# Number of closing adjacency loads processed in two column parts in a raw Bass graph-attention kernel with residual layer norm

A Trainium2 kernel in raw Bass, reviewed for correctness before it was run.

## The reference

~~~python
import numpy as np
import jax
import jax.numpy as jnp
def _softmax(x, axis=-1):
    return jax.nn.softmax(x, axis=axis)
def _gelu(x):
    return jax.nn.gelu(x, approximate=True)
def _silu(x):
    return jax.nn.silu(x)
def _sigmoid(x):
    return jax.nn.sigmoid(x)
def _layernorm(x, axis=-1, eps=1e-05):
    m = jnp.mean(x, axis=axis, keepdims=True)
    v = jnp.var(x, axis=axis, keepdims=True)
    return (x - m) / jnp.sqrt(v + eps)
def _scatter_add(tgt, idx, src, axis=0):
    return tgt.at[idx].add(src)
def _segment_sum(src, seg, n):
    return jax.ops.segment_sum(src, seg, n)
kernel_name = 'mk_adj_resnorm_d1_adj_r2_81a51c'
def setup_inputs(seed: int=0):
    np.random.seed(seed)
    _w = jnp.asarray
    def _rec_inputs():
        import jax
        import jax.numpy as jnp
        _gk = jax.random.key(seed)
        x = -0.006082 + 1.001 * jax.random.normal(jax.random.fold_in(_gk, 1), (4096, 64), jnp.float32)
        _w = (1.0 + jnp.arange(4096, dtype=jnp.float32)) ** (-0.5)
        _w = _w / _w.mean()
        _pij = jnp.clip(0.00195312 * _w[:, None] * _w[None, :], 0.0, 1.0)
        _a = jax.random.uniform(jax.random.fold_in(_gk, 2), (4096, 4096)) < _pij
        adj = _a.astype(jnp.int32)
        return (x, adj)
    x, adj = _rec_inputs()
    def _L0_gnn_setup():
        import jax, jax.numpy as jnp
        import numpy as np
        ALPHA = 0.2
        NEG_INF = -9000000000000000.0
        key = jax.random.key(seed)
        k1, k2, k3, k4 = jax.random.split(key, 4)
        N, F_IN, F_OUT = (512, 64, 64)
        h = jax.random.normal(k1, (N, F_IN), dtype=jnp.float32)
        adj = jax.random.randint(k2, (N, N), 0, 2, dtype=jnp.int32)
        lim_W = 1.414 * np.sqrt(6.0 / (F_IN + F_OUT))
        W = jax.random.uniform(k3, (F_IN, F_OUT), minval=-lim_W, maxval=lim_W, dtype=jnp.float32)
        lim_a = 1.414 * np.sqrt(6.0 / (2 * F_OUT + 1))
        a = jax.random.uniform(k4, (2 * F_OUT, 1), minval=-lim_a, maxval=lim_a, dtype=jnp.float32)
        return {'h': h, 'adj': adj, 'W': W, 'a': a}
    _L0_gnn_all = _L0_gnn_setup()
    _L0_gnn_in = {k: v for k, v in _L0_gnn_all.items() if k in ('W', 'a')}
    del _L0_gnn_all
    return {'x': x, 'adj': adj, 'L0_gnn_W': _L0_gnn_in['W'], 'L0_gnn_a': _L0_gnn_in['a']}
def reference(x, adj, L0_gnn_W, L0_gnn_a):
    import jax
    import jax.numpy as jnp
    def _L0_gnn_ref(h, adj, W, a):
        import jax, jax.numpy as jnp
        import numpy as np
        ALPHA = 0.2
        NEG_INF = -9000000000000000.0
        F_OUT = W.shape[1]
        Wh = h @ W
        a1, a2 = (a[:F_OUT, 0], a[F_OUT:, 0])
        e = (Wh @ a1)[:, None] + (Wh @ a2)[None, :]
        e = jax.nn.leaky_relu(e, negative_slope=ALPHA)
        scores = jnp.where(adj > 0, e, jnp.float32(NEG_INF))
        attention = jax.nn.softmax(scores, axis=1)
        h_prime = attention @ Wh
        return jax.nn.elu(h_prime)
    x = _layernorm(x + _L0_gnn_ref(x, adj, L0_gnn_W, L0_gnn_a), axis=-1)
    return x
_drawn_inputs = setup_inputs
def setup_inputs(seed=0):
    import zlib
    import numpy as np
    out = dict(_drawn_inputs(seed))
    spreads = {}
    factors = {}
    for name, (base, spread) in spreads.items():
        noise = np.random.default_rng([zlib.crc32(name.encode()), seed]).standard_normal(out[name].shape)
        drawn = base * np.exp(spread * noise) if base else spread * noise
        out[name] = jnp.asarray(drawn.astype(out[name].dtype))
    for name, factor in factors.items():
        out[name] = (out[name] * factor).astype(out[name].dtype)
    return out
~~~

## The kernel before

This version passed the check below.

~~~python
import concourse.bass as bass
from concourse import mybir
from contextlib import ExitStack
F32 = mybir.dt.float32
BF16 = mybir.dt.bfloat16
I32 = mybir.dt.int32
ALU = mybir.AluOpType
ACT = mybir.ActivationFunctionType
AX_X = mybir.AxisListType.X
P = 128
SLOPE = 0.2
EPS = 1e-5
BLOCKS = 2
SQUARE = 32
QUARTERS = P // SQUARE
BANK = 512
BLOCK = QUARTERS * BANK
TILES = BLOCK // P
PART_TILES = (8, 8)
PARTS = len(PART_TILES)
RING = 8
MASKS = 4
PROBS = 4
SETS = ((0, 1, 2), (3, 4, 5))
SPARE = (6, 7)
HEAD = 2 * RING
WARM = (4, 2)
AHEAD = 2
LAST = 4
OWN = 4
F_AT = (2, 3, 7, 8)
R_AT = (6, 7, 11, 12)
CAP_AT = (7, 8, 12, 13)
SUM_WH_AT = 14
EPILOGUE_AT = ((3, 4, 9, 10, 11, 12, 17), (5, 6, 13, 14, 15, 16, 21))
EXP_AT = (8, 10)
SQ_AT = (16, 20)
STORE_AT = (22, 26)
def gat_layer(nc, xt, xn, weights_in, adj, out):
    D = 64
    N = 2 * xt.shape[1]
    LOADS = adj.shape[1]
    JT = LOADS
    JH = JT // 2
    V = D + SQUARE
    FC = N // BANK
    F_BANKS = (0, 1, 2, 3) + SPARE * 2
    WH_BANKS = (4, 5)
    CONSTS = 4
    SMALL = 3
    assert 2 * D == P and 2 * SQUARE == D and N == BLOCKS * BLOCK and FC == len(F_BANKS)
    assert LOADS % RING == 0 and RING % MASKS == 0 and RING % PROBS == 0 and LOADS > HEAD
    assert sum(PART_TILES) == TILES and PARTS == 2
    with ExitStack() as ctx:
        def sb(name, shape, dt=F32):
            return ctx.enter_context(nc.sbuf_tensor(name, shape, dt))
        def sem(name):
            return ctx.enter_context(nc.semaphore(name))
        xt_s = sb("xt_s", [P, N // 2])
        xn_s = sb("xn_s", [P, N // P * D])
        weights_s = sb("weights_s", [P, 2 * D + P + 2])
        w_s = (weights_s[:, 0:D], weights_s[:, D:2 * D])
        wt_s = weights_s[0:D, 2 * D:2 * D + P]
        a_s = weights_s[0:D, 2 * D + P:2 * D + P + 2]
        half_ones = sb("half_ones", [P, 2, P])
        wa1 = sb("wa1", [P, 2, P])
        wa2 = sb("wa2", [P, 2, SQUARE])
        x_sum = sb("x_sum", [P, 1])
        x_sums = sb("x_sums", [P, P])
        ones = sb("ones", [P, P])
        heads = sb("heads", [P, QUARTERS])
        g_edge = sb("g_edge", [P, 2])
        g_heads = sb("g_heads", [P, 2, QUARTERS])
        g_max = sb("g_max", [P, 1])
        bias_q = sb("bias_q", [P, 1])
        bias_f = sb("bias_f", [P, 1])
        gt = sb("gt", [P, JT, SQUARE])
        q = sb("q", [P, JT])
        v = sb("v", [P, JT, V])
        r = sb("r", [P, N])
        mean_wh = sb("mean_wh", [P, D])
        exp_wh = sb("exp_wh", [P, D])
        edgeless_elu = sb("edgeless_elu", [P, D])
        ring = sb("ring", [P, RING, BLOCK], I32)
        mask = sb("mask", [P, MASKS, BLOCK], BF16)
        probs = sb("probs", [P, PROBS, BLOCK])
        early_h = sb("early_h", [P, PART_TILES[-1], D])
        early_den = sb("early_den", [P, PART_TILES[-1], SQUARE])
        def by_part(name, *cols):
            return [sb(f"{name}{p}", [P, tiles, *cols]) for p, tiles in enumerate(PART_TILES)]
        h_s = by_part("h_s", D)
        den_s = by_part("den_s", SQUARE)
        iso = by_part("iso")
        den = by_part("den")
        rden = by_part("rden")
        xe_s = by_part("xe_s", D)
        exp_s = by_part("exp_s", D)
        res_s = by_part("res_s", D)
        row_sum = by_part("row_sum")
        mean = by_part("mean")
        cent_s = by_part("cent_s", D)
        sq_s = by_part("sq_s", D)
        sq_sum = by_part("sq_sum")
        var = by_part("var")
        minus_half = sb("minus_half", [P, TILES])
        rstd = by_part("rstd")
        ps = ctx.enter_context(nc.psum_tensor("ps", [P, 8, BANK], F32))
        w_landed = sem("w_landed")
        xt_landed = [sem(f"xt_landed{w}") for w in range(2)]
        xn_landed = sem("xn_landed")
        adj_landed = [sem(f"adj_landed{s}") for s in range(RING)]
        first_landed = [sem(f"first_landed{c}") for c in range(1, QUARTERS)]
        consts_ready = sem("consts_ready")
        ones_ready = sem("ones_ready")
        heads_ready = sem("heads_ready")
        wa_ready = sem("wa_ready")
        wa2_ready = sem("wa2_ready")
        wa1_ready = sem("wa1_ready")
        g_ready = sem("g_ready")
        gt_ready = sem("gt_ready")
        wh_ready = sem("wh_ready")
        wh_turned = sem("wh_turned")
        edge_ready = sem("edge_ready")
        g_heads_ready = sem("g_heads_ready")
        g_heads_spread = sem("g_heads_spread")
        g_max_ready = sem("g_max_ready")
        biases_ready = sem("biases_ready")
        q_ready = sem("q_ready")
        v_den_ready = sem("v_den_ready")
        v_ready = sem("v_ready")
        v_rest_ready = sem("v_rest_ready")
        f_ready = sem("f_ready")
        r_exp = sem("r_exp")
        r_ready = sem("r_ready")
        x_sum_ready = sem("x_sum_ready")
        x_sums_ready = sem("x_sums_ready")
        sum_wh_summed = sem("sum_wh_summed")
        mean_wh_ready = sem("mean_wh_ready")
        exp_wh_ready = sem("exp_wh_ready")
        edgeless_steps = sem("edgeless_steps")
        xn_lowered = sem("xn_lowered")
        mask_ready = sem("mask_ready")
        probs_ready = sem("probs_ready")
        probs_used = sem("probs_used")
        early_turned = sem("early_turned")
        late_added = sem("late_added")
        dve_epi = [sem(f"dve_epi{p}") for p in range(PARTS)]
        pool_epi = [sem(f"pool_epi{p}") for p in range(PARTS)]
        h_exp_ready = [sem(f"h_exp_ready{p}") for p in range(PARTS)]
        sq_ready = [sem(f"sq_ready{p}") for p in range(PARTS)]
        y_ready = [sem(f"y_ready{p}") for p in range(PARTS)]
        y_stored = [sem(f"y_stored{p}") for p in range(PARTS)]
        TURN_DEN, ISO, DEN, RDEN, TURN_LOW, TURN_HIGH, H, X_EXP, RES, ROW_SUM, MEAN, CENT, SQ_SUM, VAR = range(1, 15)
        DVE_STEPS = VAR
        ISO_ELU, XE, RSTD = range(1, 4)
        POOL_STEPS = RSTD
        TOTAL = BLOCKS * LOADS
        LAST_FROM = TOTAL - LAST
        def last_parts():
            return [(LAST_FROM + p * LAST + i, LAST_FROM + i, p) for p in range(PARTS) for i in range(LAST)]
        LATE = (BLOCKS - 1, PARTS - 1)
        def through(n):
            return n + QUARTERS
        def part_cols(p):
            at = sum(PART_TILES[:p]) * SQUARE
            return slice(at, at + PART_TILES[p] * SQUARE)
        def part_of_load(buf, slot, p):
            return buf[:, slot, :].rearrange("p (c n) -> p c n", n=BANK)[:, :, part_cols(p)]
        def flat(buf, p):
            return buf[p][:, :, :].rearrange("p t d -> p (t d)")
        def over_cols(per_tile):
            return per_tile.unsqueeze(2).to_broadcast([P, per_tile.shape[1], D])
        def x_cols(b, p):
            at = (b * TILES + sum(PART_TILES[:p])) * D
            return slice(at, at + PART_TILES[p] * D)
        adj_all = adj.rearrange("b n p i -> (b n) p i")
        adj_by_row = adj.rearrange("b n p i -> p (b n) i")
        block = ctx.enter_context(nc.Block())
        @block.sync
        def _(sp):
            sp.dma_start(weights_s[:, :], weights_in).then_inc(w_landed, 16)
            for w in range(2):
                cols = slice(w * N // 4, (w + 1) * N // 4)
                sp.dma_start(xt_s[:, cols], xt[:, cols]).then_inc(xt_landed[w], 16)
            for c in range(QUARTERS):
                cols = slice(c * BANK, (c + 1) * BANK)
                sp.dma_start(ring[:, 0, cols], adj[0, 0, :, cols])\
                  .then_inc(first_landed[c - 1] if c else adj_landed[0], 16)
            for k in range(1, RING):
                sp.dma_start(ring[:, k, :], adj[0, k]).then_inc(adj_landed[k], 16)
            sp.dma_start(xn_s[:, :], xn).then_inc(xn_landed, 16)
            with sp.Fori(1, LAST_FROM // RING) as turn:
                for k in range(RING):
                    sp.wait_ge(mask_ready, through((turn - 1) * RING + k))
                    sp.dma_start(ring[:, k, :], adj_all[turn * RING + k]).then_inc(adj_landed[k], 16)
            for n in range(LAST_FROM // RING * RING, LAST_FROM):
                sp.wait_ge(mask_ready, through(n - RING))
                sp.dma_start(ring[:, n % RING, :], adj_all[n]).then_inc(adj_landed[n % RING], 16)
            for n, load, p in last_parts():
                sp.wait_ge(mask_ready, through(n - RING))
                sp.dma_start(part_of_load(ring, n % RING, p), part_of_load(adj_by_row, load, p))\
                  .then_inc(adj_landed[n % RING], 16)
        @block.gpsimd
        def _(pool):
            pool.memset(ones[:, :], 1.0).then_inc(ones_ready, 1)
            pool.memset(half_ones[:, :, :], 0.0).then_inc(consts_ready, 1)
            pool.memset(minus_half[:, :], -0.5).then_inc(consts_ready, 1)
            pool.wait_ge(consts_ready, 2)
            pool.memset(half_ones[0:D, 0, :], 1.0).then_inc(consts_ready, 1)
            pool.wait_ge(consts_ready, 3)
            pool.memset(half_ones[D:P, 1, :], 1.0).then_inc(consts_ready, 1)
            pool.wait_ge(consts_ready, CONSTS)
            pool.wait_ge(ones_ready, 1)
            pool.affine_select(out=heads[:, :], in_=ones[:, 0:QUARTERS], compare_op=ALU.is_equal, fill=0.0, base=0,
                               pattern=[[-SQUARE, QUARTERS]], channel_multiplier=1).then_inc(heads_ready, 1)
            for half, tiles in enumerate((slice(OWN, JH), slice(JH, JT))):
                pool.wait_ge(v_den_ready, half + 1)
                pool.wait_ge(wh_turned, 2 * half + 2)
                pool.tensor_tensor(v[:, tiles, 0:D], v[:, tiles, 0:D],
                                   v[:, tiles, D:D + 1].to_broadcast([P, tiles.stop - tiles.start, D]),
                                   ALU.mult).then_inc(v_rest_ready, 1)
            def extend_x(b, p):
                if b:
                    pool.wait_ge(dve_epi[p], (b - 1) * DVE_STEPS + X_EXP)
                pool.wait_ge(dve_epi[p], b * DVE_STEPS + ISO)
                pool.tensor_tensor(xe_s[p][:, :, :], edgeless_elu[:, :].unsqueeze(1).to_broadcast([P, PART_TILES[p], D]),
                                   over_cols(iso[p][:, :]), ALU.mult).then_inc(pool_epi[p], 1)
                pool.wait_ge(pool_epi[p], b * POOL_STEPS + ISO_ELU)
                pool.tensor_tensor(flat(xe_s, p), flat(xe_s, p), xn_s[:, x_cols(b, p)], ALU.add)\
                    .then_inc(pool_epi[p], 1)
            def invert_deviation(b, p):
                pool.wait_ge(dve_epi[p], b * DVE_STEPS + VAR)
                pool.tensor_tensor(rstd[p][:, :], var[p][:, :], minus_half[:, 0:PART_TILES[p]], ALU.pow).then_inc(pool_epi[p], 1)
            def scale_rows(b, p):
                pool.wait_ge(pool_epi[p], b * POOL_STEPS + RSTD)
                pool.tensor_tensor(cent_s[p][:, :, :], cent_s[p][:, :, :], over_cols(rstd[p][:, :]), ALU.mult)\
                    .then_inc(y_ready[p], 1)
            pool.wait_ge(edgeless_steps, 2)
            pool.wait_ge(xn_lowered, 1)
            for b in range(BLOCKS):
                for p in range(PARTS):
                    extend_x(b, p)
                for p in range(PARTS):
                    invert_deviation(b, p)
                    if b < BLOCKS - 1:
                        scale_rows(b, p)
        @block.scalar
        def _(act):
            def make_mask(n, slot, landed, slot_used):
                act.wait_ge(adj_landed[slot], 16 * landed)
                if slot_used:
                    act.wait_ge(probs_ready, through(n - MASKS))
                act.activation(mask[:, slot % MASKS, :], ring[:, slot, :], ACT.Relu).then_inc(mask_ready, 1)
            def make_first_mask(c):
                act.wait_ge(first_landed[c - 1] if c else adj_landed[0], 16)
                cols = slice(c * BANK, (c + 1) * BANK)
                act.activation(mask[:, 0, cols], ring[:, 0, cols], ACT.Relu).then_inc(mask_ready, 1)
            def make_part_mask(n, p):
                act.wait_ge(adj_landed[n % RING], 16 * (n // RING + 1))
                act.wait_ge(probs_ready, through(n - MASKS))
                act.activation(part_of_load(mask, n % MASKS, p), part_of_load(ring, n % RING, p), ACT.Relu)\
                   .then_inc(mask_ready, 1)
            def exp_h(b, p):
                act.wait_ge(dve_epi[p], b * DVE_STEPS + H)
                act.activation(flat(exp_s, p), flat(h_s, p), ACT.Exp).then_inc(h_exp_ready[p], 1)
            def square(b, p):
                act.wait_ge(dve_epi[p], b * DVE_STEPS + CENT)
                act.activation(flat(sq_s, p), flat(cent_s, p), ACT.Square).then_inc(sq_ready[p], 1)
            def store(b, p):
                act.wait_ge(y_ready[p], b + 1)
                act.dma_start(out[:, x_cols(b, p)], flat(cent_s, p)).then_inc(y_stored[p], 16)
            def r_chunk(c):
                act.wait_ge(f_ready, c + 1)
                act.activation(r[:, c * BANK:(c + 1) * BANK], ps[:, F_BANKS[c], :], ACT.Exp,
                               bias=bias_q[:, :], scale=-(1 - SLOPE)).then_inc(r_exp, 1)
            def exp_g(half):
                tiles = slice(half * JH, (half + 1) * JH)
                act.wait_ge(gt_ready, half + 1)
                act.activation(q[:, tiles], gt[:, tiles, 0], ACT.Exp, bias=bias_q[:, :], scale=1 - SLOPE)\
                   .then_inc(q_ready, 1)
                act.activation(v[:, tiles, D:V], gt[:, tiles, :], ACT.Exp, bias=bias_f[:, :], scale=SLOPE)\
                   .then_inc(v_den_ready, 1)
            for c in range(QUARTERS - 1):
                make_first_mask(c)
            act.wait_ge(biases_ready, 2)
            exp_g(0)
            for c in range(FC // 2):
                r_chunk(c)
            make_first_mask(QUARTERS - 1)
            for k in range(1, HEAD):
                make_mask(k, k % RING, k // RING + 1, k >= MASKS)
                if k == 2:
                    exp_g(1)
                if k == 3:
                    act.wait_ge(xt_landed[0], 16)
                    act.wait_ge(xt_landed[1], 16)
                    act.activation(r[:, N // 2:N], xt_s[:, :], ACT.Copy, accum_out=x_sum[:, :])\
                       .then_inc(x_sum_ready, 1)
                if k in R_AT:
                    act.wait_ge(x_sum_ready, 1)
                    r_chunk(FC // 2 + R_AT.index(k))
            with act.Fori(HEAD // RING, LOADS // RING) as turn:
                for k in range(RING):
                    make_mask(turn * RING + k, k, turn + 1, True)
            act.wait_ge(mean_wh_ready, 2)
            act.activation(exp_wh[:, :], exp_wh[:, :], ACT.Exp).then_inc(exp_wh_ready, 1)
            for k in range(LOADS - LAST):
                n = LOADS + k
                make_mask(n, n % RING, n // RING + 1, True)
                for p in range(PARTS):
                    if k == EXP_AT[p]:
                        exp_h(0, p)
                    if k == SQ_AT[p]:
                        square(0, p)
                    if k == STORE_AT[p]:
                        store(0, p)
            for n, load, p in last_parts():
                make_part_mask(n, p)
            for p in range(PARTS):
                exp_h(1, p)
            for p in range(PARTS):
                square(1, p)
            for p in range(PARTS):
                store(1, p)
            for p in range(PARTS):
                act.wait_ge(y_stored[p], 16 * BLOCKS)
        @block.vector
        def _(dve):
            r_blocks = r[:, :].rearrange("p (b i) -> p b i", i=BLOCK)
            def weights(b, n, slot, jt, slot_used):
                dve.wait_ge(mask_ready, through(n))
                if slot_used:
                    dve.wait_ge(probs_used, n - PROBS + 1)
                dve.scalar_tensor_tensor(out=probs[:, slot % PROBS, :], in0=r[:, b * BLOCK:(b + 1) * BLOCK],
                                         scalar=q[:, bass.ds(jt, 1)], in1=mask[:, slot % MASKS, :],
                                         op0=ALU.max, op1=ALU.min).then_inc(probs_ready, 1)
            def first_weights(c):
                dve.wait_ge(mask_ready, c + 1)
                dve.wait_ge(r_ready, c + 1)
                cols = slice(c * BANK, (c + 1) * BANK)
                dve.scalar_tensor_tensor(out=probs[:, 0, cols], in0=r[:, cols], scalar=q[:, 0:1],
                                         in1=mask[:, 0, cols], op0=ALU.max, op1=ALU.min).then_inc(probs_ready, 1)
            def part_weights(n, load, p):
                dve.wait_ge(mask_ready, through(n))
                dve.wait_ge(probs_used, n - PROBS + 1)
                dve.scalar_tensor_tensor(out=part_of_load(probs, n % PROBS, p),
                                         in0=part_of_load(r_blocks, BLOCKS - 1, p),
                                         scalar=q[:, load - LOADS:load - LOADS + 1],
                                         in1=part_of_load(mask, n % MASKS, p),
                                         op0=ALU.max, op1=ALU.min).then_inc(probs_ready, 1)
            def squares(b, p, sums, late=False):
                return ps[:, SETS[0 if late else b][sums], part_cols(p)]\
                    .rearrange("p (t s) -> p t s", s=SQUARE)
            def turn_weight_sums(b, p):
                past = b * DVE_STEPS
                dve.wait_ge(probs_used, LOADS if b == 0 else TOTAL + p * LAST)
                late = (b, p) == LATE
                dve.transpose(den_s[p][:, :, :], squares(b, p, 2, late)).then_inc(dve_epi[p], 1)
                dve.wait_ge(dve_epi[p], past + TURN_DEN)
                if late:
                    dve.wait_ge(early_turned, 3)
                    dve.tensor_tensor(den_s[p][:, :, 0], den_s[p][:, :, 0], early_den[:, :, 0], ALU.add)\
                       .then_inc(late_added, 1)
                    dve.wait_ge(late_added, 1)
                dve.tensor_scalar(iso[p][:, :], den_s[p][:, :, 0], 0.0, None, ALU.is_equal)\
                   .then_inc(dve_epi[p], 1)
                dve.wait_ge(dve_epi[p], past + ISO)
                dve.tensor_tensor(den[p][:, :], iso[p][:, :], den_s[p][:, :, 0], ALU.add).then_inc(dve_epi[p], 1)
                dve.wait_ge(dve_epi[p], past + DEN)
                dve.reciprocal(rden[p][:, :], den[p][:, :]).then_inc(dve_epi[p], 1)
            def turn_early():
                b, p = LATE
                dve.wait_ge(probs_used, TOTAL)
                dve.transpose(early_den[:, :, :], squares(b, p, 2)).then_inc(early_turned, 1)
                dve.transpose(early_h[:, :, 0:SQUARE], squares(b, p, 0)).then_inc(early_turned, 1)
                dve.transpose(early_h[:, :, SQUARE:D], squares(b, p, 1)).then_inc(early_turned, 1)
            def attend(b, p):
                past = b * DVE_STEPS
                late = (b, p) == LATE
                dve.transpose(h_s[p][:, :, 0:SQUARE], squares(b, p, 0, late)).then_inc(dve_epi[p], 1)
                dve.transpose(h_s[p][:, :, SQUARE:D], squares(b, p, 1, late)).then_inc(dve_epi[p], 1)
                dve.wait_ge(dve_epi[p], past + TURN_HIGH)
                if late:
                    dve.tensor_tensor(flat(h_s, p), flat(h_s, p), early_h[:, :, :].rearrange("p t d -> p (t d)"),
                                      ALU.add).then_inc(late_added, 1)
                    dve.wait_ge(late_added, 2)
                dve.tensor_tensor(h_s[p][:, :, :], h_s[p][:, :, :], over_cols(rden[p][:, :]), ALU.mult)\
                   .then_inc(dve_epi[p], 1)
            def add_exp(b, p):
                dve.wait_ge(h_exp_ready[p], b + 1)
                dve.wait_ge(pool_epi[p], b * POOL_STEPS + XE)
                dve.scalar_tensor_tensor(out=flat(exp_s, p), in0=flat(exp_s, p), scalar=1.0, in1=flat(xe_s, p),
                                         op0=ALU.min, op1=ALU.add).then_inc(dve_epi[p], 1)
            def add_h(b, p):
                dve.wait_ge(dve_epi[p], b * DVE_STEPS + X_EXP)
                dve.scalar_tensor_tensor(out=flat(res_s, p), in0=flat(h_s, p), scalar=0.0, in1=flat(exp_s, p),
                                         op0=ALU.max, op1=ALU.add).then_inc(dve_epi[p], 1)
            def sum_rows(b, p):
                dve.wait_ge(dve_epi[p], b * DVE_STEPS + RES)
                dve.reduce_sum(row_sum[p][:, :], res_s[p][:, :, :], AX_X).then_inc(dve_epi[p], 1)
            def centre(b, p):
                past = b * DVE_STEPS
                dve.wait_ge(dve_epi[p], past + ROW_SUM)
                dve.tensor_scalar(mean[p][:, :], row_sum[p][:, :], 1.0 / D, None, ALU.mult)\
                   .then_inc(dve_epi[p], 1)
                dve.wait_ge(dve_epi[p], past + MEAN)
                if b:
                    dve.wait_ge(y_stored[p], 16 * b)
                dve.tensor_tensor(cent_s[p][:, :, :], res_s[p][:, :, :], over_cols(mean[p][:, :]), ALU.subtract)\
                   .then_inc(dve_epi[p], 1)
            def sum_squares(b, p):
                dve.wait_ge(sq_ready[p], b + 1)
                dve.reduce_sum(sq_sum[p][:, :], sq_s[p][:, :, :], AX_X).then_inc(dve_epi[p], 1)
                dve.wait_ge(dve_epi[p], b * DVE_STEPS + SQ_SUM)
                dve.tensor_scalar(var[p][:, :], sq_sum[p][:, :], 1.0 / D, EPS, ALU.mult, ALU.add)\
                   .then_inc(dve_epi[p], 1)
            def scale_rows(b, p):
                dve.wait_ge(pool_epi[p], b * POOL_STEPS + RSTD)
                dve.tensor_tensor(cent_s[p][:, :, :], cent_s[p][:, :, :], over_cols(rstd[p][:, :]), ALU.mult)\
                   .then_inc(y_ready[p], 1)
            def cap_r(c):
                dve.wait_ge(r_exp, c + 1)
                cols = slice(c * BANK, (c + 1) * BANK)
                dve.tensor_scalar(r[:, cols], r[:, cols], 1.0, None, ALU.min).then_inc(r_ready, 1)
            def turn_wh(half, part):
                dve.wait_ge(wh_ready, 2 * half + part + 1)
                dve.transpose(v[:, half * JH:(half + 1) * JH, part * SQUARE:(part + 1) * SQUARE],
                              ps[:, WH_BANKS[part], :].rearrange("p (t s) -> p t s", s=SQUARE))\
                   .then_inc(wh_turned, 1)
            dve.wait_ge(wa_ready, 1)
            dve.wait_ge(consts_ready, CONSTS)
            dve.tensor_scalar(wa2[:, :, :], half_ones[:, :, 0:SQUARE], ps[:, SMALL, 1:2], None, ALU.mult)\
               .then_inc(wa2_ready, 1)
            dve.tensor_scalar(wa1[:, :, :], half_ones[:, :, :], ps[:, SMALL, 0:1], None, ALU.mult)\
               .then_inc(wa1_ready, 1)
            def find_edge(half):
                dve.wait_ge(g_ready, half + 1)
                dve.reduce_max(g_edge[:, half:half + 1], ps[:, SPARE[half], :], AX_X).then_inc(edge_ready, 1)
                dve.wait_ge(edge_ready, half + 1)
                dve.tensor_scalar(g_heads[:, half, :], heads[:, :], g_edge[:, half:half + 1], None, ALU.mult)\
                   .then_inc(g_heads_ready, 1)
            def turn_g(half):
                dve.transpose(gt[:, half * JH:(half + 1) * JH, :],
                              ps[:, SPARE[half], :].rearrange("p (t s) -> p t s", s=SQUARE)).then_inc(gt_ready, 1)
            dve.wait_ge(heads_ready, 1)
            dve.wait_ge(ones_ready, 1)
            find_edge(0)
            turn_g(0)
            turn_wh(0, 0)
            find_edge(1)
            dve.wait_ge(g_heads_spread, 1)
            dve.reduce_max(g_max[:, :], ps[:, SMALL, 0:2 * QUARTERS], AX_X).then_inc(g_max_ready, 1)
            dve.wait_ge(g_max_ready, 1)
            dve.tensor_scalar(bias_q[:, :], g_max[:, :], -(1 - SLOPE), None, ALU.mult).then_inc(biases_ready, 1)
            dve.tensor_scalar(bias_f[:, :], g_max[:, :], -SLOPE, None, ALU.mult).then_inc(biases_ready, 1)
            turn_wh(0, 1)
            dve.wait_ge(v_den_ready, 1)
            dve.wait_ge(wh_turned, 2)
            dve.tensor_tensor(v[:, 0:OWN, 0:D], v[:, 0:OWN, 0:D], v[:, 0:OWN, D:D + 1].to_broadcast([P, OWN, D]),
                              ALU.mult).then_inc(v_ready, 1)
            dve.wait_ge(q_ready, 1)
            cap_r(0)
            for c in range(QUARTERS):
                if c < QUARTERS - 1:
                    cap_r(c + 1)
                first_weights(c)
            for k in range(1, HEAD):
                weights(0, k, k, k, k >= PROBS)
                if k == 1:
                    turn_g(1)
                if k == 2:
                    turn_wh(1, 0)
                if k == 3:
                    turn_wh(1, 1)
                if k == 4:
                    dve.wait_ge(x_sum_ready, 1)
                    dve.tensor_scalar(x_sums[:, :], ones[:, :], x_sum[:, 0:1], None, ALU.mult)\
                       .then_inc(x_sums_ready, 1)
                if k in CAP_AT:
                    cap_r(FC // 2 + CAP_AT.index(k))
            dve.wait_ge(q_ready, 2)
            with dve.Fori(HEAD // RING, LOADS // RING) as turn:
                for k in range(RING):
                    weights(0, turn * RING + k, k, turn * RING + k, True)
            dve.wait_ge(sum_wh_summed, 1)
            dve.tensor_scalar(mean_wh[:, :], ps[:, SPARE[0], 0:D], 1.0 / N, None, ALU.mult)\
               .then_inc(mean_wh_ready, 1)
            dve.tensor_scalar(exp_wh[:, :], ps[:, SPARE[0], 0:D], 1.0 / N, 0.0, ALU.mult, ALU.min)\
               .then_inc(mean_wh_ready, 1)
            dve.wait_ge(r_ready, FC)
            dve.wait_ge(xn_landed, 16)
            dve.tensor_scalar(xn_s[:, :], xn_s[:, :], -1.0, None, ALU.add).then_inc(xn_lowered, 1)
            steps = (turn_weight_sums, attend, add_exp, add_h, sum_rows, centre, sum_squares)
            for k in range(LOADS - LAST):
                n = LOADS + k
                weights(1, n, n % RING, k, True)
                if k == 1:
                    dve.wait_ge(exp_wh_ready, 1)
                    dve.tensor_scalar(exp_wh[:, :], exp_wh[:, :], -1.0, None, ALU.add)\
                       .then_inc(edgeless_steps, 1)
                    dve.wait_ge(edgeless_steps, 1)
                    dve.wait_ge(mean_wh_ready, 2)
                    dve.scalar_tensor_tensor(out=edgeless_elu[:, :], in0=mean_wh[:, :], scalar=0.0,
                                             in1=exp_wh[:, :], op0=ALU.max, op1=ALU.add)\
                       .then_inc(edgeless_steps, 1)
                for p in range(PARTS):
                    if k in EPILOGUE_AT[p]:
                        steps[EPILOGUE_AT[p].index(k)](0, p)
            parts = last_parts()
            for numbers in parts[:LAST + AHEAD]:
                part_weights(*numbers)
            early = [(turn_weight_sums, 1, 0), (attend, 1, 0), (turn_early,), (add_exp, 1, 0), (add_h, 1, 0),
                     (sum_rows, 1, 0), (centre, 1, 0)]
            for numbers, (step, *which) in zip(parts[LAST + AHEAD:], early):
                step(*which)
                part_weights(*numbers)
            for step, *which in early[LAST - AHEAD:]:
                step(*which)
            turn_weight_sums(1, 1)
            attend(1, 1)
            sum_squares(1, 0)
            add_exp(1, 1)
            add_h(1, 1)
            scale_rows(1, 0)
            for step in (sum_rows, centre, sum_squares, scale_rows):
                step(1, 1)
        @block.tensor
        def _(pe):
            def quarter(c):
                return slice(c * SQUARE, (c + 1) * SQUARE)
            pe.wait_ge(ones_ready, 1)
            for _ in range(WARM[0]):
                pe.matmul(ps[:, 0, 0:P], ones[:, :], ones[:, :], start=True, stop=True)
            pe.wait_ge(w_landed, 16)
            pe.matmul(ps[:, SMALL, 0:2], wt_s, a_s, start=True, stop=True).then_inc(wa_ready, 1)
            def make_g(half):
                pe.wait_ge(xt_landed[half], 16)
                for b in range(2):
                    for c in range(2):
                        at = (half * 2 + c) * BANK
                        mm = pe.matmul(ps[quarter(b * 2 + c), SPARE[half], :], wa2[:, b, :], xt_s[:, at:at + BANK],
                                       start=True, stop=True)
                mm.then_inc(g_ready, 1)
            def make_wh(half, part):
                for b in range(2):
                    for c in range(2):
                        at = (half * 2 + c) * BANK
                        mm = pe.matmul(ps[quarter(b * 2 + c), WH_BANKS[part], :], w_s[b][:, quarter(part)],
                                       xt_s[:, at:at + BANK], start=True, stop=True)
                mm.then_inc(wh_ready, 1)
            def make_f(c):
                half, at = c // (FC // 2), c % (FC // 2) * BANK
                pe.matmul(ps[:, F_BANKS[c], :], wa1[:, half, :], xt_s[:, at:at + BANK],
                          start=True, stop=True).then_inc(f_ready, 1)
            for _ in range(WARM[1]):
                pe.matmul(ps[:, 0, 0:P], ones[:, :], ones[:, :], start=True, stop=True)
            pe.wait_ge(wa2_ready, 1)
            make_g(0)
            make_wh(0, 0)
            make_g(1)
            make_wh(0, 1)
            pe.wait_ge(wa1_ready, 1)
            pe.wait_ge(g_heads_ready, 2)
            pe.matmul(ps[:, SMALL, 0:2 * QUARTERS], ones[:, :], g_heads[:, :, :].rearrange("p u c -> p (u c)"),
                      start=True, stop=True).then_inc(g_heads_spread, 1)
            make_f(0)
            make_f(1)
            make_f(2)
            pe.wait_ge(g_max_ready, 1)
            make_f(3)
            pe.wait_ge(wh_turned, 2)
            make_wh(1, 0)
            make_wh(1, 1)
            def add_load(b, jt):
                n = b * LOADS + jt
                if n:
                    pe.wait_ge(probs_ready, through(n))
                for part in range(V // SQUARE):
                    for c in range(QUARTERS):
                        if n == 0 and part == 0:
                            pe.wait_ge(probs_ready, c + 1)
                        mm = pe.matmul(ps[quarter(c), SETS[b][part], :], v[:, jt, quarter(part)],
                                       probs[:, n % PROBS, c * BANK:(c + 1) * BANK],
                                       start=(jt == 0), stop=(jt == JT - 1))
                mm.then_inc(probs_used, 1)
            def add_part(n, load, p):
                b, jt = load // LOADS, load % LOADS
                weights = part_of_load(probs, n % PROBS, p)
                pe.wait_ge(probs_ready, through(n))
                for part in range(V // SQUARE):
                    for c in range(QUARTERS):
                        mm = pe.matmul(ps[quarter(c), SETS[b - p][part], part_cols(p)],
                                       v[:, jt, quarter(part)], weights[:, c, :],
                                       start=(p == 1 and load == LAST_FROM), stop=(load == TOTAL - 1))
                mm.then_inc(probs_used, 1)
            pe.wait_ge(v_ready, 1)
            pe.wait_ge(r_exp, 3)
            for jt in range(JT):
                if jt == OWN:
                    pe.wait_ge(v_rest_ready, 1)
                if jt == JH:
                    pe.wait_ge(v_rest_ready, 2)
                add_load(0, jt)
                if jt in F_AT:
                    at = F_AT.index(jt)
                    if at < len(SPARE):
                        pe.wait_ge(gt_ready, 2)
                    else:
                        pe.wait_ge(r_exp, FC // 2 + at - len(SPARE) + 1)
                    make_f(FC // 2 + at)
                if jt == SUM_WH_AT:
                    pe.wait_ge(x_sums_ready, 1)
                    pe.wait_ge(r_exp, FC)
                    pe.matmul(ps[:, SPARE[0], 0:D], x_sums[:, :], w_s[0], start=True, stop=False)
                    pe.matmul(ps[:, SPARE[0], 0:D], x_sums[:, :], w_s[1], start=False, stop=True)\
                      .then_inc(sum_wh_summed, 1)
            for jt in range(JT - LAST):
                add_load(1, jt)
            for n, load, p in last_parts():
                add_part(n, load, p)
def kernel(x, adj, L0_gnn_W, L0_gnn_a):
    import numpy as np
    import concourse.bacc as bacc
    from concourse.bass_utils import run_bass_kernel_spmd
    x, adj, W, a = (np.asarray(t) for t in (x, adj, L0_gnn_W, L0_gnn_a))
    N, D = x.shape
    order = np.arange(N).reshape(BLOCKS, QUARTERS, SQUARE, TILES).transpose(0, 1, 3, 2)
    j_order = order.reshape(BLOCKS, 2, 2, TILES, SQUARE).transpose(1, 3, 0, 2, 4).ravel()
    order = order.ravel()
    adj_rows = np.ascontiguousarray(adj.T)[j_order][:, order]
    arrays = {
        "xt": np.ascontiguousarray(x[order].T.reshape(D, 2, N // 2).transpose(1, 0, 2)).reshape(2 * D, N // 2),
        "xn": np.ascontiguousarray(x.reshape(BLOCKS, P, TILES * D).transpose(1, 0, 2)).reshape(P, N // P * D),
        "weights": np.concatenate([np.pad(W, ((0, D), (0, 0))), np.pad(W, ((D, 0), (0, 0))),
                                   np.tile(W.T, (2, 2)), np.tile(a.reshape(2, D).T, (2, 1))], axis=1),
        "adj": np.ascontiguousarray(adj_rows.reshape(N // P, P, BLOCKS, BLOCK).transpose(2, 0, 1, 3)),
    }
    nc = bacc.Bacc("TRN2", target_bir_lowering=False, num_devices=1)
    ins = {name: nc.dram_tensor(f"in_{name}", t.shape, mybir.dt.from_np(t.dtype), kind="ExternalInput").ap()
           for name, t in arrays.items()}
    out = nc.dram_tensor("out", (P, N // P * D), F32, kind="ExternalOutput").ap()
    gat_layer(nc, ins["xt"], ins["xn"], ins["weights"], ins["adj"], out)
    got = run_bass_kernel_spmd(nc, [{f"in_{name}": t for name, t in arrays.items()}], core_ids=[0])
    y = got.results[0]["out"]
    return y.reshape(P, BLOCKS, TILES, D).transpose(1, 0, 2, 3).reshape(N, D)
~~~

## The change

The kernel streams the adjacency matrix in 64 loads, builds attention weights on VectorE, accumulates sums on TensorE and overlaps each block's epilogue with later loads. The final loads of the second block are split into two column parts, so that the first part's epilogue can start while the second part is still being accumulated. This version raises the number of split loads from four to six, giving the first part's epilogue more remaining work to hide behind.

~~~diff
--- before.py
+++ after.py
@@ -25,9 +25,9 @@
 SPARE = (6, 7)
 HEAD = 2 * RING
 WARM = (4, 2)
 AHEAD = 2
-LAST = 4
+LAST = 6
 OWN = 4
 F_AT = (2, 3, 7, 8)
 R_AT = (6, 7, 11, 12)
 CAP_AT = (7, 8, 12, 13)
~~~

## The check

The check is the build for the chip, then a run in the instruction-level simulator with its race detector on. The run must end, and the outputs must be finite and agree with the reference within bounds. The ways it can end:

A. it passes
B. a data race: two accesses to the same memory (SBUF, PSUM or DRAM) that nothing orders, a PSUM bank conflict among them
C. a semaphore race: a wait that different increments can meet, or an increment or clear that is not ordered with a wait and can change what the wait sees
D. deadlock or hang: instructions wait on each other for ever, whether the build finds the cycle, the simulator stops, or the run times out
E. NaN or inf turns up in an output or on the way
F. wrong values: finite, but they differ from the reference by more than the check allows
G. a read of memory that was never written or still holds another tile's data, or an access out of bounds
H. the build refuses the kernel: no space, an operand or instruction that the hardware rules do not allow, or a check of the builder such as low-precision accumulation
I. the chip stops the program with an error

## The review, before the run

`LAST = 6` gives LOADS = 32, TOTAL = 64 and LAST_FROM = 58. There are twelve part loads, n = 58..69.

**Input ring.** `sp.Fori(1, LAST_FROM // RING)` still covers turns 1..6 (loads 8..55). The tail loop issues 56 and 57, then the parts follow. Slots 0..5 receive their ninth load at n = 64..69, which matches `16 * (n // RING + 1)`. Reuse is held by `through(n - RING)` on mask_ready. Safe.

**Mask and probs slots.** `make_part_mask` waits for probs_ready at `through(n - MASKS)`, and `part_weights` waits for probs_used at n − 3. Both counts reach n + 4 and n + 1 respectively through n = 69. Safe.

**PSUM.** Part 0 stays in banks 3–5. Part 1 goes to banks 0–2 with `start=(p == 1 and load == LAST_FROM)`. Block 0 was read out of banks 0–2 by k = 6, and the matmul at n = 64 depends on DVE work issued later. `turn_weight_sums(1, 0)` and `turn_early` wait for probs_used ≥ 64, after which PE writes only banks 0–2. The late part waits for 64 + 6 = 70, exactly the number of increments. Safe.

**DVE interleave.** `parts[:LAST + AHEAD]` issues eight parts. Four remain and are zipped with the first four `early` steps, and `early[LAST - AHEAD:]` is `early[4:]`. No step is lost or repeated.

**Tables indexed by k.** The block 1 loops on DVE and ACT are `for k in range(LOADS - LAST)`, now k = 0..25 instead of 0..27.
- EPILOGUE_AT peaks at 21, EXP_AT at 10 and SQ_AT at 20, so all of these are still reached.
- `STORE_AT = (22, 26)`: 22 is reached, but 26 is not. `if k == STORE_AT[p]: store(0, p)` therefore never fires for p = 1, and no other line issues that store.

This is the place that deserves the least trust. Following it with semaphore values:

1. Pool's `scale_rows(0, 1)` raises y_ready[1] to 1, but ACT never starts the DMA. y_stored[1] stays at 0.
2. On DVE, `centre(1, 1)` computes the mean, taking dve_epi[1] to 14 + 11 = 25. It then runs `dve.wait_ge(y_stored[p], 16 * b)` with b = 1, so it needs y_stored[1] ≥ 16.
3. The only remaining increment of y_stored[1] is `store(1, 1)`. ACT reaches it after `square(1, 1)`, which waits for dve_epi[1] ≥ 14 + CENT = 26. That increment is attached to the subtraction blocked in step 2.
4. Pool waits in `invert_deviation(1, 1)` for dve_epi[1] ≥ 28.

DVE waits on ACT and ACT waits on DVE, so neither moves. Without that cycle, ACT's closing `act.wait_ge(y_stored[p], 16 * BLOCKS)` would still be one store short for p = 1: 16 of 32.

Could another fault be reported earlier? The DVE steps before `centre(1, 1)` are all satisfiable. `sum_squares(1, 0)` needs `square(1, 0)`, which ACT reaches after `exp_h(1, 1)`, and `attend(1, 1)` has already run by then. `scale_rows(1, 0)` needs Pool's `invert_deviation(1, 0)`, which has its inputs. The wait at y_stored[1] also protects cent_s[1] from being overwritten. It blocks rather than letting the write through, so no race is exposed there. Block 0 part 1's output rows would also stay unwritten, but the run does not end, so no comparison takes place.

Shapes, dtypes and tile sizes do not depend on LAST. The early and late partial sums still cover loads 32..57 and 58..63 exactly once.

Chances: A 1%, B 1%, C 1%, D 95%, E 0%, F 1%, G 1%, H 0%, I 0%.

Forecast: D.

## The result

The version deadlocked.

~~~text
DeadlockException: Deadlock detected!
simulate(): machine quiescent with 11 timeline(s) still parked — deadlock:
  core 0 I-1935: parked on DeviceAcquire { device: Engine { engine: Pool, component: WAIT_STAGE }, role: OTHER, parts: DeviceParts { mask: 65535, mode: 0 } }
  core 0 I-1937: parked on DeviceAcquire { device: Engine { engine: DVE, component: WAIT_STAGE }, role: OTHER, parts: DeviceParts { mask: 65535, mode: 0 } }
  core 0 I-1942: parked on SemWait { wait: SyncWait { sync_type: semaphore, id: 97, ant_name: Some("barrier_Pool_Activation_PE_DVE_SP_release"), wait_mode: sem_ge_imm, wait_value: Some(1), wait_reg: None }, receive_overhead_ns: 12 }
  core 0 I-1946: parked on SemWait { wait: SyncWait { sync_type: semaphore, id: 97, ant_name: Some("barrier_Pool_Activation_PE_DVE_SP_release"), wait_mode: sem_ge_imm, wait_value: Some(1), wait_reg: None }, receive_overhead_ns: 0 }
  core 0 I-235: parked on SemWait { wait: SyncWait { sync_type: semaphore, id: 150, ant_name: Some("dve_epi1"), wait_mode: sem_ge_imm, wait_value: Some(28), wait_reg: None }, receive_overhead_ns: 35 }
  core 0 I-502: parked on SemWait { wait: SyncWait { sync_type: semaphore, id: 150, ant_name: Some("dve_epi1"), wait_mode: sem_ge_imm, wait_value: Some(26), wait_reg: None }, receive_overhead_ns: 8 }
  core 0 I-504: parked on DeviceAcquire { device: Engine { engine: Activation, component: WAIT_STAGE }, role: OTHER, parts: DeviceParts { mask: 65535, mode: 0 } }
  core 0 I-951: parked on SemWait { wait: SyncWait { sync_type: semaphore, id: 160, ant_name: Some("y_stored1"), wait_mode: sem_ge_imm, wait_value: Some(16), wait_reg: None }, receive_overhead_ns: 7 }
  core 0 I-953: parked on DeviceAcquire { device: Engine { engine: DVE, component: WAIT_STAGE }, role: OTHER, parts: DeviceParts { mask: 65535, mode: 0 } }
  core 0 I-955: parked on DeviceAcquire { device: Engine { engine: DVE, component: WAIT_STAGE }, role: OTHER, parts: DeviceParts { mask: 65535, mode: 0 } }
  core 0 I-957: parked on DeviceAcquire { device: Engine { engine: DVE, component: WAIT_STAGE }, role: OTHER, parts: DeviceParts { mask: 65535, mode: 0 } }
  Core 0: DVE waits for ACT, ACT waits for DVE.
  The program has branches, so an instruction said to be still to come may never run.
  Core 0: DVE is stuck at I-951 (TensorTensor, kernel.py:409): y_stored1 (Sem160) is 0 and must be >= 16. ACT I-506 (DMACopy, kernel.py:271) would add 16, but comes 2 instructions after I-502, where ACT is stuck.
[cut]
~~~

## Why

**The fault.** `adj` is built with N // P = 4096 // 128 = 32 loads per block, so LOADS = 32. VectorE and ScalarE both run block 1's whole loads in `for k in range(LOADS - LAST)`. With LAST = 4, k runs 0..27; with LAST = 6 it runs 0..25. Block 0's stores hang on that same counter:

- `STORE_AT = (22, 26)`
- `if k == STORE_AT[p]: store(0, p)`

k = 22 still occurs, but k = 26 does not. Python simply never emits `store(0, 1)`, and no other line issues it. The semaphore y_stored[1] keeps one increment, from `store(1, 1)`, where the code expects two.

**Code order of the two parties.** ScalarE's tail is `exp_h(1, 0)`, `exp_h(1, 1)`, `square(1, 0)`, `square(1, 1)`, `store(1, 0)`, `store(1, 1)`. VectorE's tail ends with `sum_rows`, `centre`, `sum_squares` and `scale_rows`, all for (1, 1). In `centre(1, 1)` the mean comes first, then `dve.wait_ge(y_stored[p], 16 * b)`, then the subtraction that increments dve_epi[1].

**Who waits for whom.**
1. By the code, dve_epi[1] is 14 from block 0 plus 11 up to MEAN, so 25.
2. VectorE holds the subtraction until y_stored[1] ≥ 16. The tool says: "I-951 (TensorTensor, kernel.py:409): y_stored1 (Sem160) is 0 and must be >= 16".
3. ScalarE is in `square(1, 1)`, which needs 14 + CENT = 26 on dve_epi1. I-502 is parked on exactly that value.
4. The store that would add 16 is I-506, which "comes 2 instructions after I-502". That is `store(1, 1)`, with `store(1, 0)` between them.
5. The subtraction needs the store, the store lies behind the square, and the square needs the subtraction.

GpSimd's wait for 28 (14 + VAR) is `invert_deviation(1, 1)`. That wait, the WAIT_STAGE entries and the barrier waits follow from the cycle.

**Repair (not run).** No repair is shown. A small one is `STORE_AT = (22, 25)`, which keeps LAST = 6.

By k = 25 ScalarE has already issued everything of its own that the store depends on. The square came at k = 20, and the masks VectorE needs for `sum_squares(0, 1)` at k = 21 were issued by then. GpSimd then raises y_ready[1], so the wait in `store` can be met. By the code, y_stored[1] then reaches 16 for the wait in `centre(1, 1)` and 32 for ScalarE's closing wait. Setting LAST back to 4 also restores the store; that is the version before, which passed.

Dropping the wait in `centre` would not cure it. ScalarE's `act.wait_ge(y_stored[p], 16 * BLOCKS)` would see 16 of 32, and block 0 part 1's output columns would stay unwritten.

An assertion such as `max(STORE_AT) < LOADS - LAST`, with the same bound on every entry of EXP_AT, SQ_AT and EPILOGUE_AT, would have refused this setting at build time (not run).

**Not settled.** The run stops here, so it does not show whether the repaired kernel with LAST = 6 passes the race detector and the value check, nor whether six split loads are faster than four. The part of the message shown does not print dve_epi1's value; 25 is counted from the code.

## On a chip

It would hang on a chip too. The missing store is absent from the program itself, and the two engines wait on semaphores that nothing else raises; the Trainium skill's "Debugging Trainium Hangs" names an unsatisfiable set of semaphore waits as a cause of hangs. This rests on the code and that page; no chip run is shown.

## The review in hindsight

The review was right, in both letter and mechanism. The deciding step was to recompute the loop range, "now k = 0..25 instead of 0..27", and to hold every table indexed by k against it: "22 is reached, but 26 is not."

It then did not stop at a missing output. It carried the lost increment to its waiters and predicted the values the tool printed: y_stored[1] at 0 against 16, dve_epi[1] ≥ 26 on ScalarE and ≥ 28 on GpSimd.

It also closed the choice between a hang and wrong values. It noted that the wait in `centre(1, 1)` blocks before cent_s[1] can be overwritten, and that the run therefore never reaches a comparison.

The checks on the input ring, the probs slots and the late PSUM banks agree with a deadlock that appears only in the last epilogue, though the run does not prove them separately. No real flaw shows.

## What to carry to other kernels

When a constant shortens an unrolled loop, list every table or `if k == ...` that is keyed to its counter and compare the largest entry with the new last trip. An entry past the end drops its instruction, and here no build error told of it. If that instruction carried a semaphore increment, recount every wait on that semaphore. A wait that only guards buffer reuse can become the first place to stop, and removing it would still leave the skipped work undone.
